# Two-hop normalized adjacency, top-4 neighbour aggregation, residual and layer normalization

A Trainium2 kernel in raw Bass, and a series of changes to it. Each change is traced through the code, then its result is given.

The views over `picked` fix D = 64, T = 16 and N = 2048. SP loads the adjacency in 16 tiles through four `big` buffers, the scalar engine copies each into the resident `A` with its row sums, and the tensor engine forms column sums that show which columns a tile uses. Transposed tiles go through `at` to `at_dram`, and for each tile at most 256 listed nodes are gathered back, so `product` adds the two-hop term in `ps[0]` or `ps[1]`; an overflow flag selects a branch that multiplies by all of `A`. The vector engine scales each result, finds the four largest entries per row and adds the picked rows of `xw_dram` to `hs`, followed by the normalization. Explicit semaphores order all engines and DMAs, with counts per tile such as `turned_out`, `counted`, `b_made` and `at_stored`.

## The inputs

The reference program's inputs, by name, type and shape:

~~~text
x: float32 [2048, 64]
adj: float32 [2048, 2048]
L0_gnn_theta: float32 [2]
L0_gnn_W: float32 [64, 64]
L0_gnn_b: float32 [64]
~~~

## The kernel

This version passes the check below.

~~~python
import concourse.bass as bass
from concourse import mybir
from contextlib import ExitStack
def adjacency_resnorm(nc, x, adj, theta, W, b, out):
    fp32 = mybir.dt.float32
    fp16 = mybir.dt.float16
    bf16 = mybir.dt.bfloat16
    u32 = mybir.dt.uint32
    ALU = mybir.AluOpType
    ACT = mybir.ActivationFunctionType
    AX = mybir.AxisListType
    P = 128
    N = adj.shape[0]
    D = x.shape[1]
    T = N // P
    BANK = 512
    NB = N // BANK
    TOPK = 4
    EPS = 1e-5
    LISTS = 2
    SLOTS = LISTS * P
    HALF = T // 2
    LOOK = 3
    STAGES = 4
    PICKS = 4
    AHEAD = 4
    LOOKED_AT = 384
    SUMS_AT = 3 * BANK
    EARLY = 2
    with ExitStack() as ctx:
        def sb(name, shape, dt=fp32):
            return ctx.enter_context(nc.sbuf_tensor(name, shape, dt))
        def sem(name):
            return ctx.enter_context(nc.semaphore(name))
        at_dram = nc.dram_tensor("at_dram", [T * N + 1, P + 1], fp32, kind="Internal").ap()
        at_tiles = at_dram[1:, :].rearrange("(t p j) i -> t p j i", t=T, j=T)
        xw_dram = nc.dram_tensor("xw_dram", [N, D], fp32, kind="Internal").ap()
        vec_dram = [nc.dram_tensor(f"vec_dram{n}", [P, T], fp32, kind="Internal").ap() for n in range(3)]
        A = sb("A", [P, T, N])
        big = [sb(f"big{n}", [P, N]) for n in range(STAGES)]
        stage = big
        rows = [big[0:2], big[2:4]]
        at = [sb(f"at{s}", [P, T, P + 1]) for s in range(2)]
        G = [at[s][:, :, :].rearrange("p j i -> p (j i)")[:, 0:N] for s in range(2)]
        all_edges = [big[2 * s][:, :].rearrange("p (j i) -> p j i", j=T) for s in range(2)]
        vec = sb("vec", [P, N])
        junk = sb("junk", [P, N], bf16)
        ident = sb("ident", [P, P])
        t0_ident = sb("t0_ident", [P, P])
        ones = sb("ones", [P, P])
        my_slot = sb("my_slot", [P, 2 * T])
        tile_base = sb("tile_base", [P, 2 * T])
        tile_row = sb("tile_row", [P, 2 * T])
        part_no = sb("part_no", [P, 1])
        par4 = sb("par4", [P, 2, 4])
        parity = sb("parity", [P, 2])
        count = sb("count", [P, 2])
        prefix = sb("prefix", [P, 2, P + LOOK], fp16)
        start = sb("start", [P, 2])
        end = sb("end", [P, 2])
        over = sb("over", [P, 2])
        over_sum = sb("over_sum", [P, 1])
        flag = sb("flag", [P, 1], u32)
        looked = sb("looked", [P, 2 * T, LOOK])
        local = sb("local", [P, 2 * T])
        signs = sb("signs", [P, 2 * T])
        node = sb("node", [P, 2 * T])
        node_at = sb("node_at", [P, 2 * T])
        lists = sb("lists", [P, T, 2, LISTS], u32)
        list_now = [sb(f"list_now{s}", [P, 2, LISTS], u32) for s in range(2)]
        t01 = sb("t01", [P, 2])
        d = sb("d", [P, T])
        root = sb("root", [P, T])
        y = sb("y", [P, T])
        tmp = sb("tmp", [P, T])
        tmp2 = sb("tmp2", [P, T])
        y2 = sb("y2", [P, T])
        w = sb("w", [P, T])
        r1 = sb("r1", [P, T])
        v = sb("v", [P, T])
        r2 = sb("r2", [P, T])
        d2 = sb("d2", [P, T])
        c = sb("c", [P, T])
        dc = sb("dc", [P, T])
        hs = sb("hs", [P, T, D])
        Ws = sb("Ws", [D, D])
        WT = sb("WT", [D, D])
        b_all = sb("b_all", [P, D])
        edge = [sb(f"edge{s}", [P, LISTS, P + 1]) for s in range(2)]
        own_raw = [sb(f"own_raw{s}", [P, P]) for s in range(2)]
        own = [sb(f"own{s}", [P, P]) for s in range(2)]
        top = [sb(f"top{s}", [P, 8]) for s in range(PICKS)]
        idx = [sb(f"idx{s}", [P, 8], u32) for s in range(PICKS)]
        coef = [sb(f"coef{s}", [P, 8]) for s in range(PICKS)]
        picked = [sb(f"picked{s}", [P, TOPK, D]) for s in range(PICKS)]
        mean = sb("mean", [P, T])
        var = sb("var", [P, T])
        std = sb("std", [P, T])
        rstd = sb("rstd", [P, T])
        xT = G[1][0:D, :].rearrange("f (t p) -> f t p", t=T)
        xw = vec[:, 0:T * D].rearrange("p (t f) -> p t f", t=T)
        not_own = picked[0][:, :, :].rearrange("p m f -> p (m f)").rearrange("p (t j) -> p t j", t=T)
        before = picked[1][:, 0:2, :].rearrange("p m f -> p (m f)")
        slot_no = picked[2][:, :, :].rearrange("p m f -> p (m f)")
        zero_row = picked[3][:, :, :].rearrange("p m f -> p (m f)")[0:1, 0:P + 1]
        mask = big[0][:, 0:T * T].rearrange("p (t j) -> p t j", t=T)
        past = big[0][:, BANK:BANK + 2 * SLOTS].rearrange("p (h s) -> p h s", h=2)
        inside = big[0][:, 2 * BANK:2 * BANK + 2 * SLOTS].rearrange("p (h s) -> p h s", h=2)
        pick_block = big[1][:, 0:2 * SLOTS].bitcast(fp16).rearrange("p (h r s) -> p h r s", h=2, r=2)
        sq = big[0][:, 0:T * D].rearrange("p (t f) -> p t f", t=T)
        ps = [ctx.enter_context(nc.psum_tensor(f"ps{s}", [P, N], fp32)) for s in range(2)]
        small_in = sem("small_in")
        consts = sem("consts")
        making = sem("making")
        t01_ready = sem("t01_ready")
        d2_ready = sem("d2_ready")
        x_turned = sem("x_turned")
        x_turned_out = sem("x_turned_out")
        xw_made = sem("xw_made")
        xw_out = sem("xw_out")
        xw_stored = sem("xw_stored")
        zero_stored = sem("zero_stored")
        loaded = [sem(f"loaded{s}") for s in range(STAGES)]
        resident = sem("resident")
        turned = sem("turned")
        turned_out = sem("turned_out")
        col_summed = sem("col_summed")
        w_placed = sem("w_placed")
        at_stored = [sem(f"at_stored{s}") for s in range(2)]
        rooted = sem("rooted")
        step = sem("step")
        col_ready = sem("col_ready")
        w_ready = sem("w_ready")
        vec_stored = [sem(f"vec_stored{n}") for n in range(3)]
        vec_spread = [sem(f"vec_spread{n}") for n in range(3)]
        mask_ready = sem("mask_ready")
        mask_turned = sem("mask_turned")
        prefix_ready = sem("prefix_ready")
        start_made = sem("start_made")
        over_ready = sem("over_ready")
        over_made = sem("over_made")
        flag_ready = sem("flag_ready")
        blocks_ready = sem("blocks_ready")
        looked_made = sem("looked_made")
        prefix_made = sem("prefix_made")
        local_ready = sem("local_ready")
        counted = sem("counted")
        listing = sem("listing")
        lists_ready = sem("lists_ready")
        list_taken = sem("list_taken")
        edges_in = [sem(f"edges_in{s}") for s in range(2)]
        rows_in = [[sem(f"rows_in{s}{q}") for q in range(LISTS)] for s in range(2)]
        own_in = [sem(f"own_in{s}") for s in range(2)]
        edges_ready = sem("edges_ready")
        all_in = [sem(f"all_in{s}") for s in range(2)]
        all_scaled = sem("all_scaled")
        all_ready = sem("all_ready")
        own_scaled = sem("own_scaled")
        own_ready = sem("own_ready")
        b_made = sem("b_made")
        b_out = sem("b_out")
        pass1 = sem("pass1")
        pass2 = sem("pass2")
        g_scaled = sem("g_scaled")
        g_ready = sem("g_ready")
        top_ready = sem("top_ready")
        idx_ready = sem("idx_ready")
        coef_ready = sem("coef_ready")
        picks_in = [sem(f"picks_in{s}") for s in range(PICKS)]
        weighted = sem("weighted")
        pairs = sem("pairs")
        summed = sem("summed")
        hs_ready = sem("hs_ready")
        ln_var = sem("ln_var")
        ln_root = sem("ln_root")
        finished = sem("finished")
        out_stored = sem("out_stored")
        def tile_of(buffer3, t):
            return buffer3[:, bass.ds(t, 1), :].rearrange("p o f -> p (o f)")
        def overflow_flag(engine):
            engine.wait_ge(flag_ready, 1)
            return engine.value_load(flag[0:1, 0:1])
        block = ctx.enter_context(nc.Block())
        @block.sync
        def _(sp):
            adj_tiles = adj.rearrange("(p t) k -> t p k", t=T)
            for s in range(STAGES):
                sp.dma_start(stage[s][:, :], adj_tiles[s]).then_inc(loaded[s], 16)
            with sp.Fori(1, T // STAGES) as i:
                for s in range(STAGES):
                    sp.wait_ge(resident, STAGES * (i - 1) + s + 1)
                    sp.wait_ge(col_summed, STAGES * (i - 1) + s + 1)
                    sp.dma_start(stage[s][:, :], adj_tiles[bass.ds(STAGES * i + s, 1)].rearrange("o p k -> p (o k)")).then_inc(loaded[s], 16)
            sp.wait_ge(col_ready, 1)
            sp.wait_ge(xw_stored, 16)
            sp.dma_start(vec_dram[0], y[:, :]).then_inc(vec_stored[0], 16)
            sp.wait_ge(vec_stored[0], 16)
            sp.dma_start(vec[:, :], vec_dram[0].rearrange("p t -> (p t)").rearrange("(o k) -> o k", o=1).to_broadcast([P, N])).then_inc(vec_spread[0], 16)
            def spread(n, vector):
                sp.wait_ge(col_ready, n + 1)
                sp.dma_start(vec_dram[n], vector[:, :]).then_inc(vec_stored[n], 16)
                sp.wait_ge(vec_stored[n], 16)
                sp.dma_start(vec[:, :], vec_dram[n].rearrange("p t -> (p t)").rearrange("(o k) -> o k", o=1).to_broadcast([P, N])).then_inc(vec_spread[n], 16)
            def own_rows(s, t):
                sp.dma_start(own_raw[s][:, :], at_tiles[bass.ds(t, 1), :, bass.ds(t, 1), 0:P].rearrange("a p b i -> p (a b i)")).then_inc(own_in[s], 16)
            def all_rows(s, t):
                sp.dma_start(all_edges[s], at_tiles[bass.ds(t, 1), :, :, 0:P].rearrange("o p j i -> p (o j) i")).then_inc(all_in[s], 16)
            overflow = overflow_flag(sp)
            with sp.If(overflow == 0):
                for s in range(2):
                    sp.wait_ge(at_stored[s], 16)
                    own_rows(s, s)
                for s in range(2):
                    sp.wait_ge(own_ready, s + 1)
                    sp.wait_ge(at_stored[s], 16 * 2)
                    own_rows(s, s + 2)
                    if s == 0:
                        spread(1, v)
                spread(2, c)
                for s in range(2):
                    sp.wait_ge(at_stored[s], 16 * HALF)
                with sp.Fori(2, T // 2) as i:
                    for s in range(2):
                        sp.wait_ge(own_ready, 2 * i + s - 1)
                        own_rows(s, 2 * i + s)
            with sp.Else():
                sp.wait_ge(lists_ready, 1)
                sp.wait_ge(counted, 2 * T)
                sp.wait_ge(resident, T)
                sp.wait_ge(col_summed, T)
                for s in range(2):
                    sp.wait_ge(at_stored[s], 16 * HALF)
                    all_rows(s, s)
                spread(1, v)
                spread(2, c)
                with sp.Fori(1, T // 2) as i:
                    for s in range(2):
                        sp.wait_ge(b_made, 2 * i + s - 1)
                        all_rows(s, 2 * i + s)
            sp.wait_ge(finished, 1)
            sp.dma_start(out.rearrange("(p t) f -> p t f", t=T), hs[:, :, :]).then_inc(out_stored, 16)
            sp.wait_ge(out_stored, 16)
        @block.scalar
        def _(act):
            act.dma_start(hs[:, :, :], x.rearrange("(p t) f -> p t f", t=T)).then_inc(small_in, 16)
            act.dma_start(Ws[:, :], W).then_inc(small_in, 16)
            act.dma_start(t01[:, :], theta.rearrange("(o k) -> o k", o=1).to_broadcast([P, 2])).then_inc(small_in, 16)
            act.dma_start(b_all[:, :], b.rearrange("(o k) -> o k", o=1).to_broadcast([P, D])).then_inc(small_in, 16)
            act.wait_ge(small_in, 64)
            nc.scalar.activation(t01[:, :], t01[:, :], ACT.Sigmoid).then_inc(t01_ready, 1)
            with act.Fori(0, T // STAGES) as i:
                for s in range(STAGES):
                    act.wait_ge(loaded[s], 16 * i + 16)
                    nc.scalar.activation(tile_of(A, STAGES * i + s), stage[s][:, :], ACT.Copy,
                                         accum_out=d[:, bass.ds(STAGES * i + s, 1)]).then_inc(resident, 1)
            act.wait_ge(resident, T)
            nc.scalar.activation(root[:, :], d[:, :], ACT.Sqrt).then_inc(rooted, 1)
            def take_turned(t):
                s = t % 2
                room = ps[0] if t < EARLY else ps[1]
                for h in range(2):
                    act.wait_ge(turned, 2 * t + h + 1)
                    if h == 0 and t >= 2:
                        act.wait_ge(at_stored[s], 16 * (t // 2))
                    nc.scalar.activation(at[s][:, h * HALF:(h + 1) * HALF, 0:P],
                                         room[:, h * 2 * BANK:(h + 1) * 2 * BANK].rearrange("p (j i) -> p j i", j=HALF),
                                         ACT.Copy).then_inc(turned_out, 1)
                if t < 2:
                    act.wait_ge(w_ready, 1)
                    nc.scalar.activation(at[s][:, :, P], w[:, :], ACT.Copy).then_inc(w_placed, 1)
                    act.wait_ge(w_placed, t + 1)
                act.wait_ge(turned_out, 2 * t + 2)
                act.dma_start(at_tiles[t], at[s][:, :, :]).then_inc(at_stored[s], 16)
            for t in range(EARLY):
                take_turned(t)
            act.wait_ge(local_ready, 1)
            for h in range(2):
                act.wait_ge(prefix_made, h + 1)
                for n in range(T):
                    nc.scalar.activation(junk[:, n * P:(n + 1) * P], ps[0][:, n * P:(n + 1) * P], ACT.Sign, scale=-1.0,
                                         bias=local[:, n + h * T:n + h * T + 1],
                                         accum_out=signs[:, n + h * T:n + h * T + 1]).then_inc(counted, 1)
                if h == 0:
                    take_turned(2)
                    act.wait_ge(counted, T)
            take_turned(3)
            def edges(s, n, t):
                act.wait_ge(own_in[s], 16 * n + 16)
                nc.scalar.activation(own_raw[s][:, :], own_raw[s][:, :], ACT.Copy,
                                     scale=w[:, bass.ds(t, 1)]).then_inc(own_scaled, 1)
                act.wait_ge(edges_in[s], 32 * n + 32)
                for q in range(LISTS):
                    last = nc.scalar.activation(edge[s][:, q, 0:P], edge[s][:, q, 0:P], ACT.Copy, scale=edge[s][:, q, P:P + 1])
                last.then_inc(edges_ready, 1)
            def take_b(s, t):
                act.wait_ge(b_made, t + 1)
                if isinstance(t, int) and t < 2:
                    act.wait_ge(at_stored[s], 16 * HALF)
                else:
                    act.wait_ge(idx_ready, t - 1)
                nc.scalar.activation(G[s], ps[s][:, :], ACT.Copy).then_inc(b_out, 1)
            def root_d2():
                act.wait_ge(d2_ready, 1)
                nc.scalar.activation(root[:, :], d2[:, :], ACT.Sqrt).then_inc(rooted, 1)
            overflow = overflow_flag(act)
            with act.If(overflow == 0):
                for t in range(4, T):
                    take_turned(t)
                    if t == 6:
                        edges(0, 0, 0)
                    if t == 10:
                        edges(1, 0, 1)
                take_b(0, 0)
                edges(0, 1, 2)
                take_b(1, 1)
                edges(1, 1, 3)
                root_d2()
                with act.Fori(1, T // 2 - 1) as i:
                    for s in range(2):
                        take_b(s, 2 * i + s)
                        edges(s, i + 1, 2 * i + s + 2)
                take_b(0, T - 2)
                take_b(1, T - 1)
            with act.Else():
                for t in range(4, T):
                    take_turned(t)
                take_b(0, 0)
                take_b(1, 1)
                root_d2()
                with act.Fori(1, T // 2) as i:
                    for s in range(2):
                        take_b(s, 2 * i + s)
            act.wait_ge(ln_var, 1)
            nc.scalar.activation(std[:, :], var[:, :], ACT.Sqrt).then_inc(ln_root, 1)
        @block.tensor
        def _(pe):
            pe.wait_ge(consts, 1)
            pe.wait_ge(small_in, 64)
            for t in range(T):
                nc.tensor.transpose(ps[0][0:D, t * P:(t + 1) * P], hs[:, t, :], ident[:, :])
            nc.tensor.transpose(ps[1][0:D, 0:D], Ws[:, :], ident[0:D, 0:D]).then_inc(x_turned, 1)
            def column_sums(s, i):
                pe.wait_ge(loaded[s], 16 * i + 16)
                for j in range(T):
                    mm = nc.tensor.matmul(ps[1][:, bass.ds(SUMS_AT + (STAGES * i + s) * T + j, 1)], stage[s][:, j:N:T], ones[:, 0:1],
                                          start=True, stop=True, skip_group_check=True)
                mm.then_inc(col_summed, 1)
            column_sums(0, 0)
            column_sums(1, 0)
            pe.wait_ge(x_turned_out, 1)
            for t in range(T):
                mm = nc.tensor.matmul(ps[1][:, t * D:(t + 1) * D], xT[:, t, :], WT[:, :], start=True, stop=True)
            mm.then_inc(xw_made, 1)
            column_sums(2, 0)
            column_sums(3, 0)
            with pe.Fori(1, T // STAGES) as i:
                for s in range(STAGES):
                    column_sums(s, i)
            def turn(t):
                pe.wait_ge(resident, T)
                room = ps[0] if t < EARLY else ps[1]
                for h in range(2):
                    if t not in (0, EARLY):
                        pe.wait_ge(turned_out, 2 * t + h - 1)
                    for j in range(h * HALF, (h + 1) * HALF):
                        mm = nc.tensor.transpose(room[:, j * P:(j + 1) * P], A[:, t, j:N:T], ident[:, :])
                    mm.then_inc(turned, 1)
            pe.wait_ge(xw_out, 1)
            pe.wait_ge(mask_ready, 1)
            for h in range(2):
                mm = nc.tensor.transpose(ps[1][:, BANK + h * P:BANK + (h + 1) * P],
                                         mask[:, h * HALF:(h + 1) * HALF, :].rearrange("p t j -> p (t j)"), ident[:, :])
            mm.then_inc(mask_turned, 1)
            turn(0)
            pe.wait_ge(prefix_ready, 1)
            nc.tensor.matmul(ps[1][:, 2 * BANK:2 * BANK + 2], before, count[:, :], start=True, stop=True).then_inc(start_made, 1)
            turn(1)
            pe.wait_ge(over_ready, 1)
            nc.tensor.matmul(ps[1][:, 2 * BANK + 8:2 * BANK + 10], ones[:, :], over[:, :], start=True, stop=True).then_inc(over_made, 1)
            pe.wait_ge(blocks_ready, 1)
            pe.wait_ge(flag_ready, 1)
            for t in range(T):
                h, g, r = t // HALF, (t % HALF) // 2, t % 2
                k = slice(32 * g, 32 * g + 32)
                for q in range(LISTS):
                    at = g * BANK + LOOKED_AT + ((h * 2 + r) * LISTS + q) * LOOK
                    mm = nc.tensor.matmul(ps[1][:, at:at + LOOK], pick_block[k, h, r, q * P:(q + 1) * P],
                                          prefix[k, h, P:P + LOOK], start=True, stop=True, skip_group_check=True)
            mm.then_inc(looked_made, 1)
            for h in range(2):
                if h == 1:
                    pe.wait_ge(counted, T)
                else:
                    pe.wait_ge(turned_out, 2 * EARLY)
                for t in range(HALF):
                    g, r = t // 2, t % 2
                    k = slice(32 * g, 32 * g + 32)
                    for q in range(LISTS):
                        at = (t * LISTS + q) * P
                        mm = nc.tensor.matmul(ps[0][:, at:at + P], pick_block[k, h, r, q * P:(q + 1) * P],
                                              prefix[k, h, 0:P], start=True, stop=True, skip_group_check=True)
                mm.then_inc(prefix_made, 1)
                if h == 0:
                    pe.wait_ge(local_ready, 1)
                    turn(2)
            turn(3)
            def product(s, n, t, between=()):
                pe.wait_ge(own_ready, t + 1)
                pe.wait_ge(edges_ready, t + 1)
                if isinstance(t, int) and t == 0:
                    pe.wait_ge(counted, 2 * T)
                elif isinstance(t, int) and t == 1:
                    pe.wait_ge(turned_out, 2 * T)
                else:
                    pe.wait_ge(b_out, t - 1)
                for k in range(LISTS + 1):
                    if k:
                        for other in between[k - 1:k]:
                            turn(other)
                        pe.wait_ge(rows_in[s][k - 1], 16 * n + 16)
                    for m in range(NB):
                        cols = slice(m * BANK, (m + 1) * BANK)
                        if k:
                            mm = nc.tensor.matmul(ps[s][:, cols], edge[s][:, k - 1, 0:P], rows[s][k - 1][:, cols],
                                                  start=False, stop=(k == LISTS), skip_group_check=True)
                        else:
                            mm = nc.tensor.matmul(ps[s][:, cols], own[s][:, :],
                                                  A[:, bass.ds(t, 1), cols].rearrange("p o k -> p (o k)"),
                                                  start=True, stop=False, skip_group_check=True)
                mm.then_inc(b_made, 1)
            def product_of_all(s, t):
                pe.wait_ge(all_ready, t + 1)
                if isinstance(t, int) and t == 0:
                    pe.wait_ge(counted, 2 * T)
                elif isinstance(t, int) and t == 1:
                    pe.wait_ge(turned_out, 2 * T)
                else:
                    pe.wait_ge(b_out, t - 1)
                for j in range(T):
                    for m in range(NB):
                        cols = slice(m * BANK, (m + 1) * BANK)
                        mm = nc.tensor.matmul(ps[s][:, cols], all_edges[s][:, j, :], A[:, j, cols],
                                              start=(j == 0), stop=(j == T - 1), skip_group_check=True)
                mm.then_inc(b_made, 1)
            overflow = overflow_flag(pe)
            with pe.If(overflow == 0):
                for t in range(4, 8):
                    turn(t)
                product(0, 0, 0, between=(8, 9))
                for t in range(10, T):
                    turn(t)
                product(1, 0, 1)
                with pe.Fori(1, T // 2) as i:
                    for s in range(2):
                        product(s, i, 2 * i + s)
            with pe.Else():
                for t in range(4, T):
                    turn(t)
                product_of_all(0, 0)
                product_of_all(1, 1)
                with pe.Fori(1, T // 2) as i:
                    for s in range(2):
                        product_of_all(s, 2 * i + s)
        @block.vector
        def _(dve):
            chain = [0]
            def done(ins):
                chain[0] += 1
                ins.then_inc(step, 1)
                dve.wait_ge(step, chain[0])
            dve.wait_ge(x_turned, 1)
            nc.vector.tensor_copy(xT[:, :, :], ps[0][0:D, :].rearrange("f (t p) -> f t p", t=T))
            nc.vector.tensor_copy(WT[:, :], ps[1][0:D, 0:D]).then_inc(x_turned_out, 1)
            nc.vector.tensor_tensor(hs[:, :, :], hs[:, :, :], b_all[:, None, :].to_broadcast([P, T, D]), ALU.add)
            dve.wait_ge(xw_made, 1)
            nc.vector.tensor_copy(xw, ps[1][:, 0:T * D].rearrange("p (t f) -> p t f", t=T)).then_inc(xw_out, 1)
            def inverse_root(dst, src):
                done(nc.vector.reciprocal(tmp[:, :], root[:, :]))
                done(nc.vector.tensor_tensor(tmp2[:, :], tmp[:, :], tmp[:, :], ALU.mult))
                done(nc.vector.tensor_tensor(tmp2[:, :], tmp2[:, :], src[:, :], ALU.mult))
                done(nc.vector.tensor_scalar(tmp2[:, :], tmp2[:, :], -0.5, 1.5, ALU.mult, ALU.add))
                done(nc.vector.tensor_tensor(dst[:, :], tmp[:, :], tmp2[:, :], ALU.mult))
            dve.wait_ge(col_summed, T)
            dve.wait_ge(consts, 2)
            dve.wait_ge(resident, T)
            nc.vector.scalar_tensor_tensor(out=mask, in0=ps[1][:, SUMS_AT:SUMS_AT + T * T].rearrange("p (t j) -> p t j", t=T), scalar=0.0,
                                           in1=not_own, op0=ALU.not_equal, op1=ALU.mult).then_inc(mask_ready, 1)
            dve.wait_ge(rooted, 1)
            inverse_root(y, d)
            nc.vector.tensor_tensor(y2[:, :], y[:, :], y[:, :], ALU.mult).then_inc(col_ready, 1)
            dve.wait_ge(mask_turned, 1)
            for h in range(2):
                done(nc.vector.tensor_tensor_scan(out=prefix[:, h, 0:P], data0=ones[:, :], data1=ps[1][:, BANK + h * P:BANK + (h + 1) * P],
                                                  initial=0.0, op0=ALU.mult, op1=ALU.add))
            nc.vector.tensor_copy(count[:, :], prefix[:, :, P - 1]).then_inc(prefix_ready, 1)
            dve.wait_ge(t01_ready, 1)
            nc.vector.tensor_scalar(w[:, :], y2[:, :], t01[:, 1:2], None, ALU.mult).then_inc(w_ready, 1)
            dve.wait_ge(start_made, 1)
            done(nc.vector.tensor_copy(start[:, :], ps[1][:, 2 * BANK:2 * BANK + 2]))
            done(nc.vector.tensor_tensor(end[:, :], start[:, :], count[:, :], ALU.add))
            nc.vector.tensor_scalar(over[:, :], end[:, :], float(SLOTS), None, ALU.is_gt).then_inc(over_ready, 1)
            for h in range(2):
                nc.vector.tensor_copy(prefix[:, h, P:P + 1], start[:, h:h + 1])
                nc.vector.tensor_copy(prefix[:, h, P + 1:P + 2], part_no[:, :])
                nc.vector.memset(prefix[:, h, P + 2:P + 3], 1.0)
                done(nc.vector.tensor_scalar(past[:, h, :], slot_no, end[:, h:h + 1], None, ALU.is_ge))
                done(nc.vector.scalar_tensor_tensor(out=inside[:, h, :], in0=slot_no, scalar=start[:, h:h + 1],
                                                    in1=past[:, h, :], op0=ALU.is_ge, op1=ALU.subtract))
                for r in range(2):
                    last = nc.vector.tensor_scalar(pick_block[:, h, r, :], inside[:, h, :], parity[:, r:r + 1], None, ALU.mult)
            last.then_inc(blocks_ready, 1)
            dve.wait_ge(over_made, 1)
            done(nc.vector.tensor_reduce(over_sum[:, :], ps[1][:, 2 * BANK + 8:2 * BANK + 10], AX.X, ALU.add))
            nc.vector.tensor_copy(flag[:, :], over_sum[:, :]).then_inc(flag_ready, 1)
            dve.wait_ge(looked_made, 1)
            banks = ps[1][:, :].rearrange("p (g n) -> p g n", g=NB)[:, :, LOOKED_AT:LOOKED_AT + 4 * LISTS * LOOK]
            looked_v = looked[:, :, :].rearrange("p (h g rq) l -> p h g rq l", h=2, g=NB)
            for h in range(2):
                last = nc.vector.tensor_copy(looked_v[:, h], banks.rearrange("p g (h rq l) -> p h g rq l", h=2, l=LOOK)[:, h])
            done(last)
            done(nc.vector.tensor_tensor(local[:, :], my_slot[:, :], looked[:, :, 0], ALU.subtract))
            nc.vector.tensor_scalar(local[:, :], local[:, :], 0.5, None, ALU.add).then_inc(local_ready, 1)
            for n, (result, passed) in enumerate(((r1, pass1), (r2, pass2))):
                dve.wait_ge(vec_spread[n], 16)
                if n == 0:
                    dve.wait_ge(counted, 2 * T)
                with dve.Fori(0, T // 8) as i:
                    for j in range(8):
                        nc.vector.scalar_tensor_tensor(out=junk[:, :], in0=tile_of(A, 8 * i + j), scalar=1.0, in1=vec[:, :],
                                                       op0=ALU.mult, op1=ALU.mult, accum_out=result[:, bass.ds(8 * i + j, 1)]).then_inc(passed, 1)
                        dve.wait_ge(passed, 8 * i + j + 1)
                if n == 0:
                    dve.wait_ge(pass1, T)
                    done(nc.vector.tensor_tensor(v[:, :], y2[:, :], r1[:, :], ALU.mult))
                    nc.vector.tensor_scalar(tmp[:, :], r1[:, :], t01[:, 0:1], None, ALU.mult).then_inc(col_ready, 1)
            dve.wait_ge(col_ready, 2)
            done(nc.vector.scalar_tensor_tensor(out=tmp2[:, :], in0=r2[:, :], scalar=t01[:, 1:2], in1=tmp[:, :], op0=ALU.mult, op1=ALU.add))
            done(nc.vector.tensor_tensor(tmp[:, :], tmp2[:, :], y[:, :], ALU.mult))
            done(nc.vector.tensor_scalar(d2[:, :], tmp[:, :], 1.0, None, ALU.add))
            nc.vector.tensor_copy(tmp[:, :], d2[:, :]).then_inc(d2_ready, 1)
            dve.wait_ge(rooted, 2)
            dve.wait_ge(d2_ready, 1)
            inverse_root(c, d2)
            done(nc.vector.tensor_tensor(c[:, :], c[:, :], y[:, :], ALU.mult))
            nc.vector.tensor_tensor(dc[:, :], c[:, :], d[:, :], ALU.mult).then_inc(col_ready, 1)
            dve.wait_ge(vec_spread[2], 16)
            dve.wait_ge(col_ready, 3)
            def scale(s, t):
                dve.wait_ge(b_out, t + 1)
                nc.vector.tensor_tensor(G[s], G[s], vec[:, :], ALU.mult).then_inc(g_scaled, 1)
                dve.wait_ge(g_scaled, t + 1)
                diagonal = G[s].rearrange("p (k o) -> p k o", o=T)[:, :, bass.ds(t, 1)].rearrange("p k o -> p (k o)")
                nc.vector.scalar_tensor_tensor(out=diagonal, in0=ident[:, :], scalar=dc[:, bass.ds(t, 1)], in1=diagonal,
                                               op0=ALU.mult, op1=ALU.add).then_inc(g_ready, 1)
            def find(s, r, t):
                nc.vector.max(out=top[r][:, :], in_=G[s]).then_inc(top_ready, 1)
                dve.wait_ge(top_ready, t + 1)
                nc.vector.tensor_scalar(coef[r][:, :], top[r][:, :], c[:, bass.ds(t, 1)], None, ALU.mult).then_inc(coef_ready, 1)
                nc.vector.max_index(out=idx[r][:, :], in_max=top[r][:, :], in_values=G[s]).then_inc(idx_ready, 1)
            def add_picked(r, n, t, g_tile=None):
                dve.wait_ge(picks_in[r], 16 * TOPK * (n + 1))
                dve.wait_ge(coef_ready, t + 1)
                if g_tile is not None:
                    dve.wait_ge(g_ready, g_tile + 1)
                nc.vector.tensor_tensor(picked[r][:, :, :], picked[r][:, :, :], coef[r][:, 0:TOPK, None].to_broadcast([P, TOPK, D]),
                                        ALU.mult).then_inc(weighted, 1)
                dve.wait_ge(weighted, t + 1)
                nc.vector.tensor_tensor(picked[r][:, 0:2, :], picked[r][:, 0:2, :], picked[r][:, 2:4, :], ALU.add).then_inc(pairs, 1)
                dve.wait_ge(pairs, t + 1)
                nc.vector.tensor_tensor(picked[r][:, 0, :], picked[r][:, 0, :], picked[r][:, 1, :], ALU.add).then_inc(summed, 1)
                dve.wait_ge(summed, t + 1)
                nc.vector.tensor_tensor(tile_of(hs, t), tile_of(hs, t), picked[r][:, 0, :], ALU.add).then_inc(hs_ready, 1)
            for t in range(2):
                scale(t, t)
                dve.wait_ge(g_ready, t + 1)
                find(t, t, t)
            with dve.Fori(0, (T - 4) // PICKS) as i:
                for j in range(PICKS):
                    scale(j % 2, 4 * i + j + 2)
                    add_picked(j, i, 4 * i + j, 4 * i + j + 2)
                    find(j % 2, (j + 2) % PICKS, 4 * i + j + 2)
            for t in range(T - 2, T):
                scale(t % 2, t)
                add_picked((t - 2) % PICKS, (t - 2) // PICKS, t - 2, t)
                find(t % 2, t % PICKS, t)
            for t in range(T - 2, T):
                add_picked(t % PICKS, t // PICKS, t)
            dve.wait_ge(hs_ready, T)
            done(nc.vector.tensor_reduce(mean[:, :], hs[:, :, :], AX.X, ALU.add))
            done(nc.vector.tensor_scalar(mean[:, :], mean[:, :], 1.0 / D, None, ALU.mult))
            done(nc.vector.tensor_tensor(hs[:, :, :], hs[:, :, :], mean[:, :, None].to_broadcast([P, T, D]), ALU.subtract))
            done(nc.vector.tensor_tensor(sq, hs[:, :, :], hs[:, :, :], ALU.mult))
            done(nc.vector.tensor_reduce(var[:, :], sq, AX.X, ALU.add))
            nc.vector.tensor_scalar(var[:, :], var[:, :], 1.0 / D, EPS, ALU.mult, ALU.add).then_inc(ln_var, 1)
            dve.wait_ge(ln_root, 1)
            done(nc.vector.reciprocal(rstd[:, :], std[:, :]))
            nc.vector.tensor_tensor(hs[:, :, :], hs[:, :, :], rstd[:, :, None].to_broadcast([P, T, D]), ALU.mult).then_inc(finished, 1)
        @block.gpsimd
        def _(pool):
            made = [0]
            def const(ins):
                made[0] += 1
                ins.then_inc(making, 1)
                pool.wait_ge(making, made[0])
            def keep(buffer, pattern, base, per_partition, compare=ALU.is_ge):
                const(nc.gpsimd.affine_select(out=buffer, in_=buffer, compare_op=compare, fill=0.0, base=base,
                                              pattern=pattern, channel_multiplier=per_partition))
            const(nc.gpsimd.memset(ones[:, :], 1.0))
            nc.gpsimd.affine_select(out=ident[:, :], in_=ones[:, :], compare_op=ALU.is_equal, fill=0.0, base=0,
                                    pattern=[[-1, P]], channel_multiplier=1).then_inc(consts, 1)
            const(nc.gpsimd.memset(not_own, 1.0))
            keep(not_own, [[1, T], [-1, T]], 0, 0, ALU.not_equal)
            const(nc.gpsimd.memset(before, 1.0))
            keep(before, [[1, P]], -1, -1)
            keep(before, [[-T, HALF], [0, T]], 0, 1)
            const(nc.gpsimd.memset(par4[:, :, :], 1.0))
            keep(par4[:, :, :], [[-T, 2], [-2 * T, 4]], 0, 1)
            keep(par4[:, :, :], [[T, 2], [2 * T, 4]], T - 1, -1)
            const(nc.gpsimd.tensor_tensor(par4[:, :, 0:2], par4[:, :, 0:2], par4[:, :, 2:4], ALU.add))
            const(nc.gpsimd.tensor_tensor(parity[:, :], par4[:, :, 0], par4[:, :, 1], ALU.add))
            exact = dict(allow_small_or_imprecise_dtypes=True)
            const(nc.gpsimd.iota(slot_no, [[1, SLOTS]], base=0, channel_multiplier=0, **exact))
            const(nc.gpsimd.iota(my_slot[:, :], [[0, T], [P, LISTS]], base=0, channel_multiplier=1, **exact))
            const(nc.gpsimd.iota(tile_base[:, :], [[0, 2], [T, HALF], [0, LISTS]], base=0, channel_multiplier=0, **exact))
            const(nc.gpsimd.iota(tile_row[:, :], [[N, T], [0, LISTS]], base=1, channel_multiplier=0, **exact))
            const(nc.gpsimd.memset(zero_row, 0.0))
            nc.gpsimd.iota(part_no[:, :], [[0, 1]], base=0, channel_multiplier=1, **exact).then_inc(consts, 1)
            pool.dma_start(at_dram[0:1, :], zero_row).then_inc(zero_stored, 16)
            pool.wait_ge(xw_out, 1)
            pool.dma_start(xw_dram.rearrange("(p t) f -> p t f", t=T), xw).then_inc(xw_stored, 16)
            pool.wait_ge(t01_ready, 1)
            nc.gpsimd.tensor_tensor(t0_ident[:, :], ident[:, :], t01[:, 0:1].to_broadcast([P, P]), ALU.mult).then_inc(making, 1)
            pool.wait_ge(making, made[0] + 1)
            steps = [0]
            def done(ins):
                steps[0] += 1
                ins.then_inc(listing, 1)
                pool.wait_ge(listing, steps[0])
            pool.wait_ge(local_ready, 1)
            done(nc.gpsimd.tensor_tensor(looked[:, :, 1], looked[:, :, 1], tile_base[:, :], ALU.subtract))
            pool.wait_ge(counted, 2 * T)
            done(nc.gpsimd.tensor_scalar(node[:, :], signs[:, :], T / 2.0, T * P / 2.0, ALU.mult, ALU.add))
            done(nc.gpsimd.tensor_tensor(node[:, :], node[:, :], looked[:, :, 1], ALU.add))
            done(nc.gpsimd.tensor_tensor(node_at[:, :], node[:, :], tile_row[:, :], ALU.add))
            done(nc.gpsimd.tensor_tensor(node_at[:, :], node_at[:, :], looked[:, :, 2], ALU.mult))
            done(nc.gpsimd.tensor_tensor(node[:, :], node[:, :], looked[:, :, 2], ALU.mult))
            nc.gpsimd.tensor_copy(lists[:, :, 0, :], node[:, :].rearrange("p (t q) -> p t q", t=T))
            nc.gpsimd.tensor_copy(lists[:, :, 1, :], node_at[:, :].rearrange("p (t q) -> p t q", t=T)).then_inc(lists_ready, 1)
            pool.wait_ge(resident, T)
            pool.wait_ge(col_summed, T)
            pool.wait_ge(lists_ready, 1)
            def gather(s, t):
                if not (isinstance(t, int) and t < 2):
                    pool.wait_ge(b_made, t - 1)
                nc.gpsimd.tensor_copy(list_now[s][:, :, :].rearrange("p a q -> p (a q)"),
                                      lists[:, bass.ds(t, 1), :, :].rearrange("p o a q -> p (o a q)")).then_inc(list_taken, 1)
                pool.wait_ge(zero_stored, 16)
                pool.wait_ge(at_stored[s], 16 * (t // 2 + 1) if isinstance(t, int) else 16 * HALF)
                pool.wait_ge(list_taken, t + 1)
                pool.nop(nofuse=True)
                for q in range(LISTS):
                    pool.indirect_dma_start(out=edge[s][:, q, :], out_offset=None, in_=at_dram[0:1 + N * (t + 1 if isinstance(t, int) else T), :],
                                            in_offset=bass.IndirectOffsetOnAxis(ap=list_now[s][:, 1, q:q + 1], axis=0)).then_inc(edges_in[s], 16)
                for q in range(LISTS):
                    pool.indirect_dma_start(out=rows[s][q][:, :], out_offset=None, in_=adj,
                                            in_offset=bass.IndirectOffsetOnAxis(ap=list_now[s][:, 0, q:q + 1], axis=0)).then_inc(rows_in[s][q], 16)
                pool.wait_ge(own_scaled, t + 1)
                nc.gpsimd.tensor_tensor(own[s][:, :], own_raw[s][:, :], t0_ident[:, :], ALU.add).then_inc(own_ready, 1)
            def pick(r, t):
                if not (isinstance(t, int) and t < PICKS):
                    pool.wait_ge(hs_ready, t - PICKS + 1)
                pool.wait_ge(xw_stored, 16)
                pool.wait_ge(idx_ready, t + 1)
                pool.nop(nofuse=True)
                for m in range(TOPK):
                    pool.indirect_dma_start(out=picked[r][:, m, :], out_offset=None, in_=xw_dram,
                                            in_offset=bass.IndirectOffsetOnAxis(ap=idx[r][:, m:m + 1], axis=0)).then_inc(picks_in[r], 16)
            def weigh_all(s, n, t):
                pool.wait_ge(all_in[s], 16 * n + 16)
                nc.gpsimd.tensor_tensor(all_edges[s], all_edges[s], w[:, :, None].to_broadcast([P, T, P]), ALU.mult).then_inc(all_scaled, 1)
                pool.wait_ge(all_scaled, t + 1)
                nc.gpsimd.tensor_tensor(tile_of(all_edges[s], t), tile_of(all_edges[s], t), t0_ident[:, :], ALU.add).then_inc(all_ready, 1)
            overflow = overflow_flag(pool)
            with pool.If(overflow == 0):
                for t in range(AHEAD):
                    gather(t % 2, t)
                for t in range(PICKS):
                    gather(t % 2, t + AHEAD)
                    pick(t, t)
                with pool.Fori(1, T // PICKS - 1) as i:
                    for j in range(PICKS):
                        gather(j % 2, PICKS * i + j + AHEAD)
                        pick(j, PICKS * i + j)
                for t in range(T - AHEAD, T):
                    pick(t % PICKS, t)
            with pool.Else():
                for t in range(PICKS + 2):
                    weigh_all(t % 2, t // 2, t)
                    if t >= 2:
                        pick(t - 2, t - 2)
                with pool.Fori(1, T // PICKS - 1) as i:
                    for j in range(PICKS):
                        weigh_all(j % 2, 2 * i + j // 2 + 1, PICKS * i + j + 2)
                        pick(j, PICKS * i + j)
                for t in range(T - PICKS, T):
                    if t + 2 < T:
                        weigh_all(t % 2, t // 2 + 1, t + 2)
                    pick(t % PICKS, t)
_INS = ["x", "adj", "L0_gnn_theta", "L0_gnn_W", "L0_gnn_b"]
def kernel(**inputs):
    import numpy as _np
    import concourse.bacc as _bacc
    from concourse import mybir as _mybir
    from concourse.bass_utils import run_bass_kernel_spmd as _run
    nc = _bacc.Bacc("TRN2", target_bir_lowering=False, num_devices=1)
    arrays, args = {}, []
    for name in _INS:
        a = _np.ascontiguousarray(inputs[name])
        arrays[f"in_{name}_dram"] = a
        args.append(nc.dram_tensor(f"in_{name}_dram", a.shape, _mybir.dt.from_np(a.dtype), kind="ExternalInput").ap())
    out = nc.dram_tensor("out_0_dram", inputs["x"].shape, _mybir.dt.float32, kind="ExternalOutput").ap()
    adjacency_resnorm(nc, *args, out)
    r = _run(nc, [arrays], core_ids=[0])
    return r.results[0]["out_0_dram"]
~~~

## The check

Each version is built for the chip and then run in the instruction-level simulator with its race detector on. The run must end, and the outputs must be finite and agree with the reference within bounds. A version can fail by a data race (a PSUM bank conflict among them), a semaphore race, a deadlock, NaN or inf, wrong values, a read of memory that it has not written, or a refusal by the build. The simulator fills memory that was never written with NaN and refuses most reads of bytes that still belong to an earlier tile.

## Change 1, to the kernel above

~~~diff
--- before.py
+++ after.py
@@ -659,7 +659,7 @@
                 pool.wait_ge(list_taken, t + 1)
                 pool.nop(nofuse=True)
                 for q in range(LISTS):
-                    pool.indirect_dma_start(out=edge[s][:, q, :], out_offset=None, in_=at_dram[0:1 + N * (t + 1 if isinstance(t, int) else T), :],
+                    pool.indirect_dma_start(out=edge[s][:, q, :], out_offset=None, in_=at_dram,
                                             in_offset=bass.IndirectOffsetOnAxis(ap=list_now[s][:, 1, q:q + 1], axis=0)).then_inc(edges_in[s], 16)
                 for q in range(LISTS):
                     pool.indirect_dma_start(out=rows[s][q][:, :], out_offset=None, in_=adj,
~~~

The indirect gathers into `edge[s]` now name all of `at_dram` as their source for every tile, where the early tiles named only the rows stored so far. Two things are to be checked: whether every store into the `at_dram` range that an early `gather` names is ordered before it, and whether the row numbers in `list_now` address the same rows as before.

On the branch without overflow, `gather` runs with Python integers for tiles 0 to 7. Each call waits for `zero_stored` at 16 and for `at_stored[s]` at `16 * (t // 2 + 1)`. `take_turned` refills `at[s]` only after `at_stored[s]` reaches `16 * (t // 2)`, so one store per semaphore is in flight and the count means that tile t has landed. By these waits alone, stores of later tiles, which the wider source names, are not ordered before the gather. The Trainium skill's page "DMA: Bandwidth & Descriptors" has each descriptor move given bytes, and here the addresses come from `list_now`, so the listed rows decide.

For a used slot `node` is 0 to 2047 and `tile_row` adds 2048t + 1; an unused slot is multiplied to 0. Every offset is therefore row 0 or a row from 2048t + 1 to 2048(t + 1), the block that `at_tiles[t]` stores. Both sources start at row 0 with 129 elements per row, so each offset addresses the same bytes, all written and waited for.

Verdict: it passes the check.

Result: the version passed the check.

## Change 2, to the kernel above

~~~diff
--- before.py
+++ after.py
@@ -415,8 +415,6 @@
                     pe.wait_ge(b_out, t - 1)
                 for k in range(LISTS + 1):
                     if k:
-                        for other in between[k - 1:k]:
-                            turn(other)
                         pe.wait_ge(rows_in[s][k - 1], 16 * n + 16)
                     for m in range(NB):
                         cols = slice(m * BANK, (m + 1) * BANK)
@@ -444,11 +442,9 @@
                 mm.then_inc(b_made, 1)
             overflow = overflow_flag(pe)
             with pe.If(overflow == 0):
-                for t in range(4, 8):
+                for t in range(4, T):
                     turn(t)
-                product(0, 0, 0, between=(8, 9))
-                for t in range(10, T):
-                    turn(t)
+                product(0, 0, 0)
                 product(1, 0, 1)
                 with pe.Fori(1, T // 2) as i:
                     for s in range(2):
~~~

The tensor engine now runs every remaining `turn` before `product(0, 0, 0)`, instead of placing some inside and after that product. Two things are to be checked: whether the scalar engine's `edges` calls among its `take_turned` calls can finish before any `b_made` increment, and whether `turned` and `turned_out` still pair each transposed half with its copy out of `ps[1]`.

`edges(0, 0, 0)` waits for `own_in[0]` at 16 and `edges_in[0]` at 32. SP issues `own_rows(0, 0)` once `at_stored[0]` is 16. Pool's `gather(0, 0)` issues two indirect loads into `edge[0]`, of 16 each, after `counted` is 32, and for t < 2 it skips its `b_made` wait. The `own_scaled` increment then lets Pool finish that gather and start `gather(1, 1)`, also without `b_made`, which feeds `edges(1, 0, 1)`. Both calls finish with no product done, and the scalar engine goes on to tile 15.

`turn(t)` writes half h of `ps[1]` after `turned_out` reaches `2 * t + h - 1`, which is the copy of half h of tile t − 1. `take_turned(t)` waits for `turned` at `2 * t + h + 1`. Both engines go through tiles 4 to 15 in order with two increments per tile, so each half is copied before it is overwritten, up to a count of 32. `product(0, 0, 0)` then writes `ps[0]`, free since `counted` reached 32, and `product(1, 0, 1)` writes `ps[1]` once `turned_out` is 32.

Verdict: it passes the check.

Result: the version passed the check.

## Change 3, on top of change 2

~~~diff
--- before.py
+++ after.py
@@ -48,6 +48,7 @@
         ident = sb("ident", [P, P])
         t0_ident = sb("t0_ident", [P, P])
         ones = sb("ones", [P, P])
+        ones_b = sb("ones_b", [P, 1], bf16)
         my_slot = sb("my_slot", [P, 2 * T])
         tile_base = sb("tile_base", [P, 2 * T])
         tile_row = sb("tile_row", [P, 2 * T])
@@ -107,6 +108,7 @@
         past = big[0][:, BANK:BANK + 2 * SLOTS].rearrange("p (h s) -> p h s", h=2)
         inside = big[0][:, 2 * BANK:2 * BANK + 2 * SLOTS].rearrange("p (h s) -> p h s", h=2)
         pick_block = big[1][:, 0:2 * SLOTS].bitcast(fp16).rearrange("p (h r s) -> p h r s", h=2, r=2)
+        sign_out = big[2]
         sq = big[0][:, 0:T * D].rearrange("p (t f) -> p t f", t=T)
         ps = [ctx.enter_context(nc.psum_tensor(f"ps{s}", [P, N], fp32)) for s in range(2)]
         small_in = sem("small_in")
@@ -210,12 +212,11 @@
                 for s in range(2):
                     sp.wait_ge(at_stored[s], 16)
                     own_rows(s, s)
+                spread(1, v)
                 for s in range(2):
                     sp.wait_ge(own_ready, s + 1)
                     sp.wait_ge(at_stored[s], 16 * 2)
                     own_rows(s, s + 2)
-                    if s == 0:
-                        spread(1, v)
                 spread(2, c)
                 for s in range(2):
                     sp.wait_ge(at_stored[s], 16 * HALF)
@@ -246,13 +247,17 @@
             act.dma_start(Ws[:, :], W).then_inc(small_in, 16)
             act.dma_start(t01[:, :], theta.rearrange("(o k) -> o k", o=1).to_broadcast([P, 2])).then_inc(small_in, 16)
             act.dma_start(b_all[:, :], b.rearrange("(o k) -> o k", o=1).to_broadcast([P, D])).then_inc(small_in, 16)
+            def keep_tile(s, i):
+                act.wait_ge(loaded[s], 16 * i + 16)
+                nc.scalar.activation(tile_of(A, STAGES * i + s), stage[s][:, :], ACT.Copy,
+                                     accum_out=d[:, bass.ds(STAGES * i + s, 1)]).then_inc(resident, 1)
+            for s in range(STAGES):
+                keep_tile(s, 0)
             act.wait_ge(small_in, 64)
             nc.scalar.activation(t01[:, :], t01[:, :], ACT.Sigmoid).then_inc(t01_ready, 1)
-            with act.Fori(0, T // STAGES) as i:
+            with act.Fori(1, T // STAGES) as i:
                 for s in range(STAGES):
-                    act.wait_ge(loaded[s], 16 * i + 16)
-                    nc.scalar.activation(tile_of(A, STAGES * i + s), stage[s][:, :], ACT.Copy,
-                                         accum_out=d[:, bass.ds(STAGES * i + s, 1)]).then_inc(resident, 1)
+                    keep_tile(s, i)
             act.wait_ge(resident, T)
             nc.scalar.activation(root[:, :], d[:, :], ACT.Sqrt).then_inc(rooted, 1)
             def take_turned(t):
@@ -277,7 +282,7 @@
             for h in range(2):
                 act.wait_ge(prefix_made, h + 1)
                 for n in range(T):
-                    nc.scalar.activation(junk[:, n * P:(n + 1) * P], ps[0][:, n * P:(n + 1) * P], ACT.Sign, scale=-1.0,
+                    nc.scalar.activation(sign_out[:, n * P:(n + 1) * P], ps[0][:, n * P:(n + 1) * P], ACT.Sign, scale=-1.0,
                                          bias=local[:, n + h * T:n + h * T + 1],
                                          accum_out=signs[:, n + h * T:n + h * T + 1]).then_inc(counted, 1)
                 if h == 0:
@@ -306,10 +311,8 @@
             with act.If(overflow == 0):
                 for t in range(4, T):
                     take_turned(t)
-                    if t == 6:
-                        edges(0, 0, 0)
-                    if t == 10:
-                        edges(1, 0, 1)
+                edges(0, 0, 0)
+                edges(1, 0, 1)
                 take_b(0, 0)
                 edges(0, 1, 2)
                 take_b(1, 1)
@@ -335,25 +338,28 @@
         @block.tensor
         def _(pe):
             pe.wait_ge(consts, 1)
+            def column_sums(s, i):
+                upper = stage[s][:, :].bitcast(bf16)[:, 1:2 * N:2]
+                pe.wait_ge(loaded[s], 16 * i + 16)
+                for j in range(T):
+                    mm = nc.tensor.matmul(ps[1][:, bass.ds(SUMS_AT + (STAGES * i + s) * T + j, 1)], upper[:, j:N:T], ones_b[:, :],
+                                          start=True, stop=True, skip_group_check=True)
+                mm.then_inc(col_summed, 1)
+            for s in range(STAGES):
+                column_sums(s, 0)
             pe.wait_ge(small_in, 64)
             for t in range(T):
                 nc.tensor.transpose(ps[0][0:D, t * P:(t + 1) * P], hs[:, t, :], ident[:, :])
             nc.tensor.transpose(ps[1][0:D, 0:D], Ws[:, :], ident[0:D, 0:D]).then_inc(x_turned, 1)
-            def column_sums(s, i):
-                pe.wait_ge(loaded[s], 16 * i + 16)
-                for j in range(T):
-                    mm = nc.tensor.matmul(ps[1][:, bass.ds(SUMS_AT + (STAGES * i + s) * T + j, 1)], stage[s][:, j:N:T], ones[:, 0:1],
-                                          start=True, stop=True, skip_group_check=True)
-                mm.then_inc(col_summed, 1)
-            column_sums(0, 0)
-            column_sums(1, 0)
+            column_sums(0, 1)
+            column_sums(1, 1)
             pe.wait_ge(x_turned_out, 1)
             for t in range(T):
                 mm = nc.tensor.matmul(ps[1][:, t * D:(t + 1) * D], xT[:, t, :], WT[:, :], start=True, stop=True)
             mm.then_inc(xw_made, 1)
-            column_sums(2, 0)
-            column_sums(3, 0)
-            with pe.Fori(1, T // STAGES) as i:
+            column_sums(2, 1)
+            column_sums(3, 1)
+            with pe.Fori(2, T // STAGES) as i:
                 for s in range(STAGES):
                     column_sums(s, i)
             def turn(t):
@@ -518,8 +524,6 @@
             nc.vector.tensor_scalar(local[:, :], local[:, :], 0.5, None, ALU.add).then_inc(local_ready, 1)
             for n, (result, passed) in enumerate(((r1, pass1), (r2, pass2))):
                 dve.wait_ge(vec_spread[n], 16)
-                if n == 0:
-                    dve.wait_ge(counted, 2 * T)
                 with dve.Fori(0, T // 8) as i:
                     for j in range(8):
                         nc.vector.scalar_tensor_tensor(out=junk[:, :], in0=tile_of(A, 8 * i + j), scalar=1.0, in1=vec[:, :],
@@ -602,6 +606,7 @@
                 const(nc.gpsimd.affine_select(out=buffer, in_=buffer, compare_op=compare, fill=0.0, base=base,
                                               pattern=pattern, channel_multiplier=per_partition))
             const(nc.gpsimd.memset(ones[:, :], 1.0))
+            const(nc.gpsimd.memset(ones_b[:, :], 1.0))
             nc.gpsimd.affine_select(out=ident[:, :], in_=ones[:, :], compare_op=ALU.is_equal, fill=0.0, base=0,
                                     pattern=[[-1, P]], channel_multiplier=1).then_inc(consts, 1)
             const(nc.gpsimd.memset(not_own, 1.0))
~~~

Column sums now read the upper bf16 halves of `stage`, sign outputs move from `junk` to `big[2]`, and several early steps are reordered, with one `counted` wait dropped. Two things are to be checked: whether each `upper` column sum is nonzero exactly where the fp32 sum was, and whether `sign_out` writes are ordered against every other use of `big[2]`.

`upper` takes bf16 elements 1, 3, 5 and so on of each row, the top 16 bits of every fp32 value: sign, 8 exponent bits, 7 mantissa bits. A nonzero normal weight has a nonzero exponent, so its upper half is nonzero, and zero stays zero. Sums of nonnegative edge weights are then nonzero in the same columns, and the mask tests only `ALU.not_equal` against 0.0. `ones_b` is set and awaited through `making` before the `consts` increment that the tensor engine waits for.

The scalar engine writes `sign_out` after `resident` is 16 and after `local_ready`, which the vector engine raises once `col_summed` was 16; loads and reads of `big[2]` as a stage are over. The 32 Sign instructions each raise `counted`. The second half waits for 16, and the gathers into `rows[1][0]` and `all_rows` wait for 32. `junk` is now written by the vector engine alone, so pass 1 needs no `counted` wait. `spread(1, v)` still waits for `col_ready` at 2, raised after pass 1, and the moved `edges` calls need no product. The moved column sums of tiles 4 to 7 wait for reloads that need `resident` and `col_summed` of tiles 0 to 3, raised before the scalar and tensor engines wait for `small_in`.

Verdict: it passes the check.

Result: the version passed the check.

## Change 4, to the kernel above

~~~diff
--- before.py
+++ after.py
@@ -107,6 +107,7 @@
         past = big[0][:, BANK:BANK + 2 * SLOTS].rearrange("p (h s) -> p h s", h=2)
         inside = big[0][:, 2 * BANK:2 * BANK + 2 * SLOTS].rearrange("p (h s) -> p h s", h=2)
         pick_block = big[1][:, 0:2 * SLOTS].bitcast(fp16).rearrange("p (h r s) -> p h r s", h=2, r=2)
+        sign_out = big[2]
         sq = big[0][:, 0:T * D].rearrange("p (t f) -> p t f", t=T)
         ps = [ctx.enter_context(nc.psum_tensor(f"ps{s}", [P, N], fp32)) for s in range(2)]
         small_in = sem("small_in")
@@ -210,6 +211,7 @@
                 for s in range(2):
                     sp.wait_ge(at_stored[s], 16)
                     own_rows(s, s)
+                spread(1, v)
                 for s in range(2):
                     sp.wait_ge(own_ready, s + 1)
                     sp.wait_ge(at_stored[s], 16 * 2)
~~~

A name `sign_out` is given to `big[2]`, and a `spread(1, v)` call is added before the loop that holds the existing one on the path without overflow. Two things are to be checked: whether every write of `vec` by `spread` is ordered against the vector engine's reads of `vec`, and whether the waits on `vec_stored[1]` and `vec_spread[1]` cover the DMAs they guard.

The vector engine's second pass starts at `dve.wait_ge(vec_spread[n], 16)` with n = 1 and reads `vec` in 16 instructions. The first `spread(1, v)` supplies that 16. The second call broadcasts into `vec` again after `col_ready` at 2 and `vec_stored[1]` at 16, and neither follows the pass, so this write is not ordered against those reads.

A step issued before that broadcast breaks first. The first call ends by issuing the DMA that reads `vec_dram[1]` and raises `vec_spread[1]`. SP then waits for `own_ready` and `at_stored[0]`, which come from Pool and scalar work on tiles 0 and 2, and issues `own_rows(0, 2)`. The second call finds `col_ready` already at 2 and writes `v` into `vec_dram[1]` with no wait on `vec_spread[1]`, while the read can be in flight. The Trainium skill's page "DMA: Bandwidth & Descriptors" says nothing orders DMAs across the 16 engines, so here the shared queue gives no order between that read and this write. The `vec_stored[1]` wait that follows is met by the first call's 16. The bytes rewritten are equal, yet the write races the read.

Verdict: it fails with a data race.

Result: the version failed with a data race.

~~~text
RaceCondition: Single-core race (core 0)
WRITE(vec_dram1) without proper synchronization with prior op READ(vec_dram1) that updates vec_spread1 to 16, but this WRITE only waited on vec_spread1 >= 0. Both are SDMA packets (numbered per (queue, engine) ring, over the whole run, in the order their producers registered them): prior is packets on HWDGE queue of SP (qSPDynamicHW) engines 0,1,2,3,4,5,6,7,8,9,10,11,12,13,14,15 (#21 on engine 0); current is packets on HWDGE queue of SP (qSPDynamicHW) engines 0,1,2,3,4,5,6,7,8,9,10,11,12,13,14,15 (#23 on engine 0): the two DMAs spray these bytes over their engines differently (or the simulator [cut]
[cut]
~~~
